# A change to a kernel

A Trainium2 kernel in raw Bass. Each change is traced through the code before it is run; then its result is given, and at the end why.

## The inputs

From the reference program:

~~~python
kernel_name = 'mk_early_fusion_d1_tok_img768_r4_c7b5cc'
~~~

The reference program's inputs, by name, type and shape:

~~~text
x: float32 [4, 64, 112, 112]
txt: float32 [4, 512, 192]
L0_tok_W: float32 [192, 576]
L0_tok_b: float32 [192]
L0_attn_theta: float32 [96]
L0_attn_W_combine: float32 [192, 96]
L0_ffn_w1: float32 [192, 96]
L0_ffn_b1: float32 [96]
L0_ffn_w2: float32 [96, 8]
L0_ffn_b2: float32 [8]
L0_ffn_down_w: float32 [8, 192, 256]
L0_ffn_down_b: float32 [8, 256]
L0_ffn_up_w: float32 [8, 256, 192]
L0_ffn_gamma: float32 [192]
L0_ffn_beta: float32 [192]
~~~

## The kernel

This version passes the check below. Parts that the changes do not touch are left out, as marked.

~~~python
import math
from contextlib import ExitStack
import numpy as np
import concourse.bass as bass
from concourse import mybir
F32 = mybir.dt.float32
F16 = mybir.dt.float16
I32 = mybir.dt.int32
ALU = mybir.AluOpType
ACT = mybir.ActivationFunctionType
AX_X = mybir.AxisListType.X
ds = bass.ds
P = 128
B, C_IN, HW = 4, 64, 112
DIM = 192
# ... lines 16 to 19 left out
T = IMG + TXT
NTOK = B * T
HEADS, DK = 12, 8
GROUPS, LANES = 3, 4
EXPERTS, EXP_D = 8, 256
# ... lines 25 to 35 left out
TILE_IMG = 2 * SIDE
# ... lines 37 to 39 left out
CH = 456
CHUNKS = T // CH
NCHUNK = B * CHUNKS
KT = -(-T // P)
LAST_KEYS = T - (KT - 1) * P
T_PAD = KT * P
# ... lines 46 to 48 left out
ST = 3
SN = ST * P
NSUPER = NTOK // SN
CHUNK_D = EXP_D // P
# ... lines 53 to 59 left out
def wait_apart(engine, sem, value, idle):
    engine.wait_ge(sem, value)
    engine.sem_inc(idle, 1)
class Steps:
    def __init__(self, engine, sem, base=0):
        self.engine, self.sem, self.base, self.n = engine, sem, base, 0
# ... lines 66 to 69 left out
    def settle(self, idle=None):
        if idle is None:
            self.engine.wait_ge(self.sem, self.base + self.n)
        else:
            wait_apart(self.engine, self.sem, self.base + self.n, idle)
def newton_rsqrt(nc, do, y, x, t, ti):
# ... lines 76 to 79 left out
    for _ in range(3):
        do.settle()
        do(nc.vector.scalar_tensor_tensor(t, y, -0.5, y, ALU.mult, ALU.mult))
        do.settle()
        do(nc.vector.tensor_tensor(t, t, x, ALU.mult))
        do.settle()
        do(nc.vector.scalar_tensor_tensor(y, t, 1.5, y, ALU.add, ALU.mult))
def row_stats(nc, do, idle, src, n, rows, stats, mv):
# ... lines 88 to 90 left out
    do.settle(idle)
    for i in range(n):
        do(nc.vector.bn_aggr(mv[0:rows, i, :], stats[0:rows, i, :]))
def row_rstd(nc, do, n, rows, mv, vare, rstd, tmp, tmpi):
    do.settle()
    do(nc.vector.tensor_scalar(vare[0:rows, 0:n], mv[0:rows, 0:n, 1], LN_EPS, None, ALU.add))
    newton_rsqrt(nc, do, rstd[0:rows, 0:n], vare[0:rows, 0:n], tmp[0:rows, 0:n], tmpi[0:rows, 0:n])
    do.settle()
def cos_argument(nc, do, arg, x, k, r):
    do.settle()
    do(nc.vector.tensor_scalar(k, x, 1.0 / (2 * math.pi), ROUND_MAGIC, ALU.mult, ALU.add))
# ... lines 102 to 104 left out
    do(nc.vector.scalar_tensor_tensor(r, k, -TWO_PI_HI, x, ALU.mult, ALU.add))
    do.settle()
    do(nc.vector.scalar_tensor_tensor(r, k, -TWO_PI_LO, r, ALU.mult, ALU.add))
    do.settle()
    do(nc.vector.scalar_tensor_tensor(arg, r, -1.0, r, ALU.mult, ALU.min))
def tokens_phase(nc, x, txt, tok_w, tok_b, theta, ident16, h_s, q_s, kt_s, qt_s):
    with ExitStack() as ctx:
        def sb(name, shape, dt=F32):
            return ctx.enter_context(nc.sbuf_tensor(name, shape, dt))
        def ps(name, shape, dt=F32):
            return ctx.enter_context(nc.psum_tensor(name, shape, dt))
        def sem(name):
            return ctx.enter_context(nc.semaphore(name))
        xband = {k: sb(f"xband_{k}", [P, XROWS, HW]) for k in ("top", "odd", "even")}
        planes = [sb(f"planes{i}", [P, 3, XROWS, SIDE]) for i in range(2)]
        w01 = sb("w01", [P, 3, DIM])
        w2 = sb("w2_taps", [P, 3, DIM])
        bias = sb("tok_bias", [P, DIM])
# ... lines 123 to 126 left out
        h = [sb(f"h{i}", [P, TILES, DIM]) for i in range(RING)]
        h_txt = sb("h_txt", [P, TILES, DIM])
# ... lines 129 to 144 left out
        h_ps = [ps(f"h_ps{i}", [P, TILES, 256]) for i in range(2)]
        k_ps = ps("k_ps", [P, 4, 512], F16)
        q_ps = ps("q_ps", [P, 4, 512], F16)
        consts_loaded = sem("consts_loaded")
        cleared = sem("cleared")
# ... lines 150 to 166 left out
        idle = sem("idle")
# ... lines 168 to 186 left out
        def build_plane(eng, copy, built, b, k, kx, wait):
            if wait:
                loads = b if k == 0 else b * 3 + (k - 1) // 2
                wait_apart(eng, x_loaded[buffer_of(k)], loads * BAND_DMAS + BAND_DMAS, idle)
                wait_apart(eng, conv_done, b * BANDS + max(k + 1, 2), idle)
# ... lines 192 to 197 left out
        def _(sp):
            for kx in range(3):
                for ky, dst in ((0, w01[0:C_IN, kx, :]), (1, w01[C_IN:P, kx, :]), (2, w2[0:C_IN, kx, :])):
                    sp.dma_start(dst, tok_w[ky, kx]).then_inc(consts_loaded, 16)
            sp.dma_start(bias[:], tok_b.partition_broadcast(P)).then_inc(consts_loaded, 16)
            sp.dma_start(theta_sb[:], theta.partition_broadcast(P)).then_inc(consts_loaded, 16)
            sp.dma_start(id16[:], ident16).then_inc(consts_loaded, 16)
            sp.wait_ge(cleared, 6)
            def load_band(b, k, where, built):
                wait_apart(sp, planes_act, b * BANDS + built + 2, idle)
                wait_apart(sp, planes_pool, (b * BANDS + built + 2) * 2, idle)
                rows = x[ds(b, 1)].rearrange("b c (r two) w -> (b c) two r w", two=2)
# ... lines 210 to 215 left out
            with sp.Fori(0, B) as b:
                load_band(b, 0, "top", -1)
                for k in range(1, BANDS):
                    load_band(b, k, buffer_of(k), k - 1 if k > 2 else k - 2)
                    if k == 3:
                        wait_apart(sp, stored[(UNITS - 1) % RING], b * (UNITS // RING * UNIT_STORES) + UNIT_STORES, idle)
                        sp.dma_start(h_txt[:], txt[ds(b, 1)].rearrange("b (t p) d -> p (b t) d", p=P)).then_inc(txt_loaded, 16)
        @block.gpsimd
        def _(pool):
            for k in ("top", "odd", "even"):
                nc.gpsimd.memset(xband[k][:], 0.0).then_inc(cleared, 1)
            for par in range(2):
                nc.gpsimd.memset(planes[par][:, 0, :, 0], 0.0).then_inc(cleared, 1)
# ... lines 229 to 238 left out
        def _(act):
# ... lines 240 to 247 left out
            def expand(b, k):
# ... lines 249 to 251 left out
                hi = q_hi[par][0:rows].rearrange("p t (h d) -> p (t h) d", d=DK).unsqueeze(2)
                lo = q_lo[par][0:rows].rearrange("p t (h d) -> p (t h) d", d=DK).unsqueeze(2)
# ... lines 254 to 256 left out
                for dst, src in ((kf[:, :, 0:2, :], hi), (kf[:, :, 2:4, :], lo), (qf[:, :, 0:4:2, :], hi), (qf[:, :, 1:4:2, :], lo)):
                    nc.scalar.activation(dst, src.broadcast_to(both), ACT.Copy).then_inc(forms_ready, 1)
            def evacuate(b, k):
# ... lines 260 to 267 left out
                for src, dst in ((k_out, kt_s), (q_out, qt_s)):
                    act.dma_start(dst[ds(b, 1), :, :, at:at + tok].rearrange("b p g t -> (b p) g t"),
                                  src[k % RING][:, :, 0:tok]).then_inc(stored[k % RING], 16)
                act.wait_ge(split_ready, n + 1)
                for src, dst in ((h_of(k), h_s), (q[k % RING], q_s)):
                    act.dma_start(dst[ds(b * T + at, tok), :].rearrange("(t p) d -> p t d", p=rows),
# ... lines 274 to 291 left out
        def _(dve):
            pre = Steps(dve, dve_steps)
            nc.vector.memset(w2[C_IN:P, :, :], 0.0).then_inc(cleared, 1)
            pre(nc.vector.memset(half_pi[:], math.pi / 2))
            dve.wait_ge(consts_loaded, 12 * 16)
# ... lines 297 to 299 left out
            dve.sem_inc(planes_act, 2)
            dve.sem_inc(planes_pool, 4)
            dve.sem_inc(conv_done, 2)
            dve.sem_inc(h_evacuated, 2)
            dve.sem_inc(t_evacuated, 2)
            dve.sem_inc(transposed, 2)
            dve.sem_inc(forms_ready, 2 * FORM_STEPS)
            for r in range(RING):
                dve.sem_inc(stored[r], UNIT_STORES)
            dve.sem_inc(theta_arg, 1)
            dve.wait_ge(theta_sin, 1)
            pre(nc.vector.tensor_scalar(cos_theta[:], cos_theta[:], Q_SCALE, None, ALU.mult))
            def front(b, k, do):
                n, par, rows = b * UNITS + k, k % 2, rows_of(k)
                dve.wait_ge(stored[k % RING], (b * (UNITS // RING) + k // RING) * UNIT_STORES + UNIT_STORES)
                if k < BANDS:
                    dve.wait_ge(conv_done, b * BANDS + k + 3)
                    ins = nc.vector.tensor_tensor(h_of(k)[0:rows], h_ps[k % 2][0:rows, :, 0:DIM],
                                                  bias[0:rows].unsqueeze(1).broadcast_to([rows, TILES, DIM]), ALU.add)
# ... lines 319 to 322 left out
                row_stats(nc, do, idle, h_of(k), TILES, rows, stats, mv)
                row_rstd(nc, do, TILES, rows, mv, vare, rstd, tmp, tmpi)
                for t in range(TILES):
                    do(nc.vector.tensor_scalar(normed[0:rows, t, :], h_of(k)[0:rows, t, 0:HALF], mv[0:rows, t, 0:1],
                                               rstd[0:rows, t:t + 1], ALU.subtract, ALU.mult))
                cos_argument(nc, do, arg[par][0:rows], normed[0:rows], rounds[0:rows], rest[0:rows])
                do.settle()
                dve.sem_inc(arg_ready, 1)
            def back(b, k, do):
                n, par, rows = b * UNITS + k, k % 2, rows_of(k)
                dve.wait_ge(sine_ready, n + 1)
                do(nc.vector.tensor_tensor(q[k % RING][0:rows], sine[par][0:rows],
                                           cos_theta[0:rows].unsqueeze(1).broadcast_to([rows, TILES, HALF]), ALU.mult))
# ... lines 336 to 341 left out
                dve.sem_inc(split_ready, 1)
# ... lines 343 to 359 left out
        def _(pe):
            pe.wait_ge(consts_loaded, 12 * 16)
            pe.wait_ge(cleared, 6)
            def convolve(b, k):
# ... lines 364 to 366 left out
                for t in range(TILES):
                    for m in range(6):
                        oy, kx, w = m // 3, m % 3, (w01, w2)[m // 3]
                        at = (2 * t + oy) * SIDE
                        plane = planes[k % 2][:, kx].rearrange("p r c -> p (r c)")
                        last = nc.tensor.matmul(h_ps[k % 2][0:TILE_IMG, t, 0:DIM], plane[:, at:at + TILE_IMG], w[:, kx, :],
                                                start=(m == 0), stop=(m == 5))
                last.then_inc(conv_done, 1)
            def transpose(b, k):
# ... lines 376 to 378 left out
                for form, out in ((k_form, k_ps), (q_form, q_ps)):
                    for t in range(TILES):
                        for g in range(GROUPS):
                            last = nc.tensor.transpose(out[:, g, t * rows:(t + 1) * rows],
                                                       form[par][0:rows, t, g * P:(g + 1) * P], id16[0:rows, 0:rows])
                last.then_inc(transposed, 1)
# ... lines 385 to 392 left out
class ExpertWeights:
    def __init__(self, nc, ctx):
        def sb(name, shape, dt=F32):
            return ctx.enter_context(nc.sbuf_tensor(name, shape, dt))
        self.comb = sb("comb", [P, DIM])
        self.den = sb("den_select_sb", [P, P])
# ... lines 399 to 401 left out
        self.unscale = sb("unscale", [P, 2])
        self.b1 = sb("b1_sb", [HALF, 1])
        self.w2 = sb("w2_sb", [HALF + 1, EXPERTS])
        self.down_bias = sb("down_bias", [P, EXPERTS * CHUNK_D])
# ... lines 406 to 412 stand in the diff
    SCORE_BUFS = 3
    E_SCALE = 1.0 / (Q_SCALE * Q_SCALE * math.sqrt(DK))
    K_BUF, Q_BUF, V_BUF = GROUPS * T_PAD, UNITS_T * CH, KT * HALF
    with ExitStack() as ctx:
        def sb(name, shape, dt=F32):
            return ctx.enter_context(nc.sbuf_tensor(name, shape, dt))
        def ps(name, shape, dt=F32):
            return ctx.enter_context(nc.psum_tensor(name, shape, dt))
        def sem(name):
            return ctx.enter_context(nc.semaphore(name))
        keys = sb("keys", [P, 2 * K_BUF], F16)
        queries = sb("queries", [P, 2 * Q_BUF], F16)
# ... lines 425 to 431 stand in the diff
        cleared = sem("att_cleared")
        keys_loaded = sem("keys_loaded")
        values_loaded = sem("values_loaded")
        queries_loaded = sem("queries_loaded")
        scores_ready = sem("scores_ready")
        probs_ready = sem("probs_ready")
# ... lines 438 to 447 stand in the diff
        top, low = sb("w_top", [P, 2]), sb("w_low", [P, 2])
        all_tops = sb("w_all_tops", [P, 2 * P])
        exponent, scale_bits = sb("w_exponent", [P, 2], I32), sb("w_scale_bits", [P, 2], I32)
        comb_cleared = sem("comb_cleared")
        consts_loaded = sem("consts_loaded_e")
        stage_loaded = sem("stage_loaded")
        top_ready = sem("top_ready")
# ... lines 455 to 460 stand in the diff
            return (c + 1) * (KT * GROUPS) + AHEAD
        @block.sync
        def _(sp):
            sp.wait_ge(cleared, CLEARS)
            def load_batch(b):
                par = b % 2
                kdst = keys[:, par * K_BUF:(par + 1) * K_BUF].rearrange("p (g t) -> p g t", g=GROUPS)
                sp.dma_start(kdst[:, :, 0:T], kt_s[b]).then_inc(keys_loaded, 16)
                wait_apart(sp, keys_loaded, (b + 1) * 16, idle)
                vdst = values[:, par * V_BUF:(par + 1) * V_BUF].rearrange("p (t d) -> p t d", d=HALF)
                full = (KT - 1) * P
                sp.dma_start(vdst[:, 0:KT - 1, :],
                             q_s[b * T:b * T + full, :].rearrange("(t p) d -> p t d", p=P)).then_inc(values_loaded, 16)
                sp.dma_start(vdst[0:LAST_KEYS, KT - 1, :], q_s[b * T + full:(b + 1) * T, :]).then_inc(values_loaded, 16)
                wait_apart(sp, values_loaded, (b + 1) * 32, idle)
            def load_queries(c):
                buf = (c % 2) * Q_BUF
                for j in range(LANES):
                    lane = slice(32 * j, 32 * j + 32)
                    dst = queries[lane, ds(buf, Q_BUF)].rearrange("p (g j t) -> p g j t", g=GROUPS, j=LANES)[:, :, j, :]
                    src = qt_s[ds(c // CHUNKS, 1), lane].rearrange("b p g t -> (b p) g t")[:, :, ds(c % CHUNKS * CH, CH)]
# ... lines 482 to 490 stand in the diff
                    sp.dma_start(stage[rows, k, 0:GATE_AT].rearrange("p (e d) -> p e d", e=EXPERTS),
                                 down_w[:, features, :].rearrange("e p d -> p e d")).then_inc(stage_loaded, 16)
                    sp.dma_start(stage[rows, k, GATE_AT:STACK], w1[features, :]).then_inc(stage_loaded, 16)
                def const(dst, src):
                    sp.dma_start(dst, src).then_inc(consts_loaded, 16)
                sp.wait_ge(comb_cleared, 1)
                for j in range(LANES):
                    for g in range(GROUPS):
                        at, row = 32 * j + DK * g, (LANES * g + j) * DK
                        const(weights.comb[at:at + DK, :], w_combine[row:row + DK, :])
                const(weights.den[:], den_select)
                const(weights.id16[:], ident16)
                const(weights.b1[:], b1.rearrange("(p a) -> p a", a=1))
                const(weights.w2[0:HALF, :], w2)
                const(weights.w2[HALF:HALF + 1, :], b2.rearrange("(a e) -> a e", a=1))
                const(weights.down_bias[:], down_b)
                const(weights.up[:], up_w.rearrange("e (c p) h -> p (e c) h", c=CHUNK_D))
                const(weights.gamma[:], gamma.partition_broadcast(P))
                const(weights.beta[:], beta.partition_broadcast(P))
                sp.wait_ge(top_ready, 1)
                sp.dma_start(max_s, top[:]).then_inc(top_stored, 16)
                sp.wait_ge(top_stored, 16)
                sp.dma_start(all_tops[:], max_s.rearrange("p r -> (p r)").partition_broadcast(P)).then_inc(tops_loaded, 16)
# ... lines 514 to 518 left out
            for b in range(B):
                if 1 <= b < B - 1:
                    load_batch(b + 1)
                with sp.Fori(b * CHUNKS + 2, min((b + 1) * CHUNKS + 2, NCHUNK)) as c:
                    wait_apart(sp, pv_done, chunk_done(c - 2), idle)
                    load_queries(c)
                    store_out(c - 2)
            sp.sem_inc(queries_loaded, Q_DMAS)
            sp.sem_inc(keys_loaded, 16)
            store_out(NCHUNK - 2)
            store_out(NCHUNK - 1)
            sp.wait_ge(consts_loaded, N_CONSTS * 16)
        @block.vector
        def _(dve):
            def split_weights():
# ... lines 534 to 543 left out
                do(nc.vector.scalar_tensor_tensor(top[:], low[:], -1.0, top[:], ALU.mult, ALU.max))
                do.settle()
                dve.sem_inc(top_ready, 1)
# ... lines 547 to 551 left out
                do(nc.vector.tensor_scalar(exponent[:], exponent[:], -1.0, 254.0 + W_EXPONENT, ALU.mult, ALU.add))
                do.settle()
                do(nc.vector.tensor_scalar(scale_bits[:], exponent[:], float(MAX_SCALE_BITS), float(1 << 23), ALU.min, ALU.mult))
                do.settle()
                do(nc.vector.tensor_scalar(weights.unscale[:].bitcast(I32), scale_bits[:], -1.0,
                                           float((254 - Y_SCALE_LOG2) << 23), ALU.mult, ALU.add))
                scale = scale_bits[:].bitcast(F32)
                for i, part in enumerate(parts):
                    do(nc.vector.tensor_scalar(weights.w_hi[:, :, part], stage[:, :, part], scale[:, i:i + 1], None, ALU.mult))
                do.settle()
                for i, part in enumerate(parts):
# ... lines 563 to 571 stand in the diff
                    strips = v_tile[i][0:rows, g * P:(g + 1) * P].rearrange("p (j x) -> p j x", x=32)
                    ones.append(nc.vector.memset(strips[:, :, 3 * DK + g], Q_SCALE))
# ... lines 574 to 588 stand in the diff
            def place_values(n, tile, rows, start):
                wait_apart(pool, pv_done, n * GROUPS + (AHEAD - GROUPS), idle)
                dst = v_tile[tile][0:rows].rearrange("p (g r) -> p g r", r=VROW)[:, :, 0:P]
                dst = dst.rearrange("p g (j x) -> p g j x", x=32)[:, :, :, 0:DK]
                src = values[0:rows, ds(start, HALF)].rearrange("p (g j d) -> p g j d", g=GROUPS, j=LANES)
                nc.gpsimd.tensor_copy(dst, src).then_inc(v_ready, 1)
            with pool.Fori(0, NCHUNK) as c:
                buf = (c // CHUNKS % 2) * V_BUF
                wait_apart(pool, values_loaded, (c // CHUNKS) * 32 + 32, idle)
# ... lines 598 to 602 left out
        def _(act):
            nc.scalar.preload_act_table(ACT.Exp)
            def exps(n):
                for k in range(HEAD_PAIRS):
# ... lines 607 to 609 left out
                    nc.scalar.activation(probs[:, PAIR * k:PAIR * (k + 1), :], scores[k % SCORE_BUFS][:, :, 0:CH],
                                         ACT.Exp, scale=E_SCALE).then_inc(probs_ready, 1)
            with act.Fori(0, NCHUNK) as c:
# ... lines 613 to 617 left out
        def _(pe):
            def score(k, key_at, query_at):
                for m in range(PAIR):
                    u = PAIR * k + m
                    last = nc.tensor.matmul(scores[k % SCORE_BUFS][:, m, 0:CH], keys[:, ds(key_at + (u // LANES) * T_PAD, P)],
                                            queries[:, ds(query_at + u * CH, CH)], start=True, stop=True)
                last.then_inc(scores_ready, 1)
            def weigh(g, tile, par, stop):
                for j in range(LANES):
                    at = g * P + 32 * j
                    last = nc.tensor.matmul(out_ps[32 * j:32 * j + 32, par, 0:CH], v_tile[tile][:, at:at + 32],
                                            probs[:, LANES * g + j, :], start=False, stop=stop)
                last.then_inc(pv_done, 1)
            def key_tile(n, here, after, tile, par, stop=False):
                for g in range(GROUPS):
                    for k in (2 * g, 2 * g + 1):
                        pe.wait_ge(probs_ready, n * HEAD_PAIRS + (k + 1))
                        ahead = k + SCORE_BUFS
                        score(ahead % HEAD_PAIRS, *(here if ahead < HEAD_PAIRS else after))
# ... lines 637 to 642 stand in the diff
            for k in range(SCORE_BUFS):
                score(k, 0, 0)
            with pe.Fori(0, NCHUNK // 2) as m:
                for par in range(2):
# ... lines 647 to 662 stand in the diff
        def ps(name, shape, dt=F32):
            return ctx.enter_context(nc.psum_tensor(name, shape, dt))
# ... lines 665 to 674 stand in the diff
        hid = sb("hid", [HALF + 1, SN])
        logit = sb("logit", [P, ST, EXPERTS])
        expo = sb("expo", [P, ST, EXPERTS])
        route = sb("route", [P, ST, 2 * EXPERTS])
        top = sb("top", [P, ST, EXPERTS])
        pick = sb("pick", [P, ST, EXPERTS])
        left = sb("left", [P, ST, 2 * EXPERTS])
        gates = [sb(f"gates{i}", [P, ST, EXPERTS]) for i in range(2)]
        s1, s2 = sb("s1", [P, ST]), sb("s2", [P, ST])
        zt = [sb(f"zt{i}", [P, CHUNK_D, SN]) for i in range(2)]
        moe = [sb(f"moe{i}", [P, ST, DIM]) for i in range(2)]
        fin = [sb(f"fin{i}", [P, ST, DIM]) for i in range(2)]
        stats = sb("stats_e", [P, ST, 6])
        mv = sb("mv_e", [P, ST, 2])
# ... lines 689 to 695 stand in the diff
        cleared = sem("cleared_e")
        loaded = [sem(f"loaded{i}") for i in range(2)]
        pre_mm = sem("pre_mm")
        pre_act = sem("pre_act")
        pre_dve = sem("pre_dve")
        down_done = sem("down_done")
        z_ready = sem("z_ready")
# ... lines 703 to 709 stand in the diff
        block = ctx.enter_context(nc.Block())
        def all_supertiles(eng, body):
            body(0, 0, 0, False, True)
            with eng.Fori(0, NSUPER // 2 - 1) as i:
                body(i * 2 + 1, 1, i, True, True)
                body(i * 2 + 2, 0, i + 1, True, True)
            body(NSUPER - 1, 1, NSUPER // 2 - 1, True, False)
# ... lines 717 to 731 stand in the diff
                    load_next(i * 2 + par, par)
                    store(i * 2 + par, par)
            for par in range(2):
                store(NSUPER - 2 + par, par)
            for par in range(2):
# ... lines 737 to 778 stand in the diff
            copy_yt(0, 0)
            gate_hidden(0)
            gate_exp(0)
            all_supertiles(act, body)
        @block.vector
        def _(dve):
            nc.vector.memset(hid[HALF:HALF + 1, :], 1.0).then_inc(cleared, 1)
            do = Steps(dve, dve_steps)
            do(nc.vector.memset(route[:], -1.0))
# ... lines 788 to 820 stand in the diff
                                               ALU.subtract, ALU.mult))
# ... lines 822 to 828 stand in the diff
                nc.vector.tensor_tensor(logit[:], lg, s1[:].unsqueeze(2).broadcast_to([P, ST, EXPERTS]),
                                        ALU.subtract).then_inc(pre_dve, 1)
            def gate_top2(s, par):
                wide = [P, ST, EXPERTS]
                dve.wait_ge(pre_act, s * 3 + 3)
                do(nc.vector.tensor_reduce(s1[:], expo[:], AX_X, ALU.add))
                do.settle()
                do(nc.vector.reciprocal(s2[:], s1[:]))
                do.settle()
                do(nc.vector.tensor_tensor(route[:, :, 0:EXPERTS], expo[:], s2[:].unsqueeze(2).broadcast_to(wide), ALU.mult))
                do.settle(idle)
                for t in range(ST):
                    do(nc.vector.max(top[:, t, :], route[:, t, 0:EXPERTS]))
                do.settle()
                do(nc.vector.tensor_copy(pick[:, :, 0:2], top[:, :, 0:2]))
                do.settle(idle)
# ... lines 845 to 847 left out
                do(nc.vector.tensor_tensor(top[:], route[:, :, 0:EXPERTS], left[:, :, 0:EXPERTS], ALU.subtract))
                do.settle()
                do(nc.vector.tensor_reduce(s1[:], top[:], AX_X, ALU.add))
                do.settle()
                do(nc.vector.tensor_scalar(s1[:], s1[:], GATE_EPS, None, ALU.add))
                do.settle()
                do(nc.vector.reciprocal(s2[:], s1[:]))
                do.settle()
                do(nc.vector.tensor_tensor(gates[par][:], top[:], s2[:].unsqueeze(2).broadcast_to(wide), ALU.mult))
                do.settle()
# ... lines 858 to 913 stand in the diff
                for w, k in parts:
                    last = nc.tensor.matmul(out, w[:, k, columns], yt[par][:, k, :], start=((w, k) == parts[0]),
# ... lines 916 to 922 stand in the diff
                                                   weights.id16[:])
                last.then_inc(pre_mm, 1)
            def gate_hidden(s, par):
                pe.wait_ge(pre_act, s * 3 + 1)
                times_y(pre_ps[0:HALF, 0, 0:SN], par, slice(GATE_AT, STACK)).then_inc(pre_mm, 1)
            def gate_logits(s):
                pe.wait_ge(pre_act, s * 3 + 2)
                for t in range(ST):
                    last = nc.tensor.matmul(pre_ps[:, 1, t * EXPERTS:(t + 1) * EXPERTS], hid[:, t * P:(t + 1) * P], weights.w2[:],
                                            start=True, stop=True)
                last.then_inc(pre_mm, 1)
            def go_down(s, par, e):
                pe.wait_ge(z_ready, s * EXPERTS + (e + 1))
                for c in range(CHUNK_D):
                    at = (e * CHUNK_D + c) * P
                    last = times_y(z_ps[e % 2][:, c, 0:SN], par, slice(at, at + P))
# ... lines 939 to 970 stand in the diff
            all_supertiles(pe, body)
def fusion_kernel(nc, x, txt, tok_w, tok_b, theta, w_combine, w1, b1, w2, b2, down_w, down_b, up_w, gamma, beta,
                  ident16, den_select, out):
    h_s = nc.dram_tensor("h_scratch", (NTOK, DIM), F32).ap()
# ... lines 975 to 988 stand in the diff
        j, r = divmod(m, 32)
        g = r // DK if r < GROUPS * DK else min(r - GROUPS * DK, 0)
        select[32 * j + GROUPS * DK + g, m] = 1.0
    return select
def kernel(**inputs):
# ... lines 994 to 996 left out
    arrays = {
        "x": given["x"],
        "txt": given["txt"],
        "tok_w": np.ascontiguousarray(given["L0_tok_W"].reshape(DIM, C_IN, 3, 3).transpose(2, 3, 1, 0)),
        "tok_b": given["L0_tok_b"],
        "theta": given["L0_attn_theta"],
        "w_combine": np.ascontiguousarray(given["L0_attn_W_combine"].T),
        "w1": given["L0_ffn_w1"],
        "b1": given["L0_ffn_b1"],
        "w2": given["L0_ffn_w2"],
        "b2": given["L0_ffn_b2"],
        "down_w": given["L0_ffn_down_w"],
# ... lines 1009 to 1011 left out
        "beta": given["L0_ffn_beta"],
        "ident16": np.eye(P, dtype=np.float16),
        "den_select": _denominator_rows(),
# ... lines 1015 to 1017 left out
    for name, a in arrays.items():
        in_maps[f"in_{name}"] = a
        args.append(nc.dram_tensor(f"in_{name}", a.shape, mybir.dt.from_np(a.dtype), kind="ExternalInput").ap())
    args.append(nc.dram_tensor("out_0", (B, T, DIM), F32, kind="ExternalOutput").ap())
# ... lines 1022 to 1024 left out
~~~

## The check

Each version is built for the chip and then run in the instruction-level simulator with its race detector on. The run must end, and the outputs must be finite and agree with the reference within bounds. A version can fail by a data race, a semaphore race, a deadlock, NaN or inf, wrong values, a read of memory that it has not written, or a refusal by the build. The simulator fills memory that was never written with NaN and refuses most reads of bytes that still belong to an earlier tile.

## Change 1, to the kernel above

~~~diff
--- before.py
+++ after.py
@@ -406,7 +406,7 @@
         self.up = sb("up", [P, EXPERTS * CHUNK_D, DIM])
         self.gamma = sb("gamma_sb", [P, DIM])
         self.beta = sb("beta_sb", [P, DIM])
-def attention_phase(nc, q_s, kt_s, qt_s, ot_s, weights, max_s, w_combine, den_select, ident16, w1, b1, w2, b2, down_w,
+def attention_phase(nc, q_s, kt_s, qt_s, at_s, weights, max_s, w_combine, den_select, ident16, w1, b1, w2, b2, down_w,
                     down_b, up_w, gamma, beta):
     UNITS_T = GROUPS * LANES
     HEAD_PAIRS = UNITS_T // PAIR
@@ -425,7 +425,9 @@
         values = sb("values", [P, 2 * V_BUF])
         v_tile = [sb(f"v_tile{i}", [P, GROUPS * VROW]) for i in range(3)]
         probs = sb("probs", [P, UNITS_T, CH])
+        sums = sb("sums", [P, 2, CH])
         out_sb = sb("out_sb", [P, 2 * CH])
+        rden = sb("rden", [P, CH])
         zeros = sb("zeros", [P, CH], F16)
         scores = [ps(f"scores{i}", [P, PAIR, 512]) for i in range(SCORE_BUFS)]
         out_ps = ps("out_ps", [P, 2, 512])
@@ -438,10 +440,12 @@
         pv_done = sem("pv_done")
         v_ready = sem("v_ready")
         out_evacuated = sem("out_evacuated")
+        den_spread = sem("den_spread")
+        out_ready = sem("out_ready")
         out_stored = sem("out_stored")
         idle = sem("idle_a")
         AHEAD = 4
-        CLEARS = 8
+        CLEARS = 9
         Q_DMAS = LANES * 16
         stage = sb("w_stage", [P, FORMS, STACK])
         largest, smallest = sb("w_largest", [P, 2, FORMS]), sb("w_smallest", [P, 2, FORMS])
@@ -455,6 +459,7 @@
         top_stored = sem("top_stored")
         tops_loaded = sem("tops_loaded")
         split_steps = sem("split_steps")
+        divide_steps = sem("divide_steps")
         N_CONSTS = LANES * GROUPS + 9
         block = ctx.enter_context(nc.Block())
         def chunk_done(c):
@@ -482,9 +487,9 @@
                     sp.dma_start(dst, src).then_inc(queries_loaded, 16)
                 wait_apart(sp, queries_loaded, c * Q_DMAS + Q_DMAS, idle)
             def store_out(c):
-                wait_apart(sp, out_evacuated, c + 3, idle)
-                sp.dma_start(ot_s[:, ds(c * CH, CH)], out_sb[:, ds(c % 2 * CH, CH)]).then_inc(out_stored, 16)
-                wait_apart(sp, out_stored, c * 16 + 48, idle)
+                wait_apart(sp, out_ready, c + 3, idle)
+                sp.dma_start(at_s[:, ds(c * CH, CH)], out_sb[:, ds(c % 2 * CH, CH)]).then_inc(out_stored, 16)
+                wait_apart(sp, out_stored, c * 16 + 64, idle)
             def load_weights():
                 for k, row, feature, n in STACK_ROWS:
                     rows, features = slice(row, row + n), slice(feature, feature + n)
@@ -563,9 +568,10 @@
                     do(nc.vector.scalar_tensor_tensor(weights.w_lo[:, :, part], stage[:, :, part], scale[:, i:i + 1],
                                                       weights.w_hi[:, :, part], ALU.mult, ALU.subtract))
                 do.settle()
+            nc.vector.memset(sums[:], 1.0).then_inc(cleared, 1)
             for buf in (queries, keys, zeros, *v_tile):
                 nc.vector.memset(buf[:], 0.0).then_inc(cleared, 1)
-            dve.wait_ge(cleared, 6)
+            dve.wait_ge(cleared, 7)
             ones = []
             for i, rows in ((0, P), (1, P), (2, LAST_KEYS)):
                 for g in range(GROUPS):
@@ -574,15 +580,25 @@
             ones[-2].then_inc(cleared, 1)
             ones[-1].then_inc(cleared, 1)
             dve.sem_inc(out_evacuated, 2)
-            dve.sem_inc(out_stored, 32)
+            dve.sem_inc(out_stored, 48)
+            dve.sem_inc(out_ready, 1)
             dve.sem_inc(pv_done, AHEAD)
             nc.vector.memset(weights.comb[:], 0.0).then_inc(comb_cleared, 1)
             split_weights()
+            def divide(done, par):
+                dve.wait_ge(den_spread, done + 1)
+                dve.wait_ge(out_stored, done * 16 + 16)
+                nc.vector.reciprocal(rden[:], out_ps[:, par, 0:CH]).then_inc(divide_steps, 1)
+                dve.wait_ge(divide_steps, done + 1)
+                nc.vector.tensor_tensor(out_sb[:, par * CH:(par + 1) * CH], sums[:, par, :], rden[:],
+                                        ALU.mult).then_inc(out_ready, 1)
+                dve.wait_ge(out_ready, done + 2)
             with dve.Fori(0, NCHUNK // 2) as m:
                 for par in range(2):
+                    divide(m * 2 + par, 1 - par)
                     dve.wait_ge(pv_done, chunk_done(m * 2 + par))
-                    dve.wait_ge(out_stored, m * 32 + (par * 16 + 16))
-                    nc.vector.tensor_copy(out_sb[:, par * CH:(par + 1) * CH], out_ps[:, par, 0:CH]).then_inc(out_evacuated, 1)
+                    nc.vector.tensor_copy(sums[:, par, :], out_ps[:, par, 0:CH]).then_inc(out_evacuated, 1)
+            divide(NCHUNK, 1)
         @block.gpsimd
         def _(pool):
             pool.wait_ge(cleared, CLEARS)
@@ -637,6 +653,9 @@
                     if g == 0:
                         pe.wait_ge(v_ready, n + 1)
                     weigh(g, tile, par, stop and g == GROUPS - 1)
+            def spread_denominators(chunks, par):
+                pe.wait_ge(out_evacuated, chunks + 2)
+                nc.tensor.matmul(out_ps[:, par, 0:CH], weights.den[:], sums[:, par, :], start=True, stop=True).then_inc(den_spread, 1)
             pe.wait_ge(cleared, CLEARS)
             pe.wait_ge(keys_loaded, 16)
             pe.wait_ge(queries_loaded, Q_DMAS)
@@ -647,16 +666,21 @@
                     c = m * 2 + par
                     k_buf, q_buf = (m // (CHUNKS // 2) % 2) * K_BUF, par * Q_BUF
                     next_k, next_q = ((c + 1) // CHUNKS % 2) * K_BUF, (1 - par) * Q_BUF
-                    pe.wait_ge(out_evacuated, c + 1)
+                    pe.wait_ge(out_ready, c + 1)
                     nc.tensor.matmul(out_ps[:, par, 0:CH], zeros[:, 0:P], zeros[:], start=True, stop=False)
                     with pe.Fori(0, PAIRS) as i:
                         at = k_buf + i * (2 * P)
                         key_tile(c * KT + i * 2, (at, q_buf), (at + P, q_buf), 0, par)
                         key_tile(c * KT + i * 2 + 1, (at + P, q_buf), (at + 2 * P, q_buf), 1, par)
+                    pe.wait_ge(consts_loaded, N_CONSTS * 16)
+                    spread_denominators(c, 1 - par)
                     pe.wait_ge(queries_loaded, c * Q_DMAS + 2 * Q_DMAS)
                     pe.wait_ge(keys_loaded, ((c + 1) // CHUNKS) * 16 + 16)
                     key_tile(c * KT + KT - 1, (k_buf + (KT - 1) * P, q_buf), (next_k, next_q), 2, par, stop=True)
-def experts_phase(nc, h_s, ot_s, weights, out):
+            spread_denominators(NCHUNK, 1)
+def experts_phase(nc, h_s, at_s, weights, out):
+    UP_RING = 4
+    UPS = EXPERTS * ST
     with ExitStack() as ctx:
         def sb(name, shape, dt=F32):
             return ctx.enter_context(nc.sbuf_tensor(name, shape, dt))
@@ -665,10 +689,9 @@
         def sem(name):
             return ctx.enter_context(nc.semaphore(name))
         h_in = [sb(f"h_in{i}", [P, ST, DIM]) for i in range(2)]
-        ot = [sb(f"ot{i}", [P, SN]) for i in range(2)]
-        rden = sb("rden", [P, SN])
-        att = sb("att", [P, SN])
+        att = [sb(f"att{i}", [P, SN]) for i in range(2)]
         h2 = [sb(f"h2_{i}", [P, ST, DIM]) for i in range(2)]
+        h2_beta = [sb(f"h2_beta{i}", [P, ST, DIM]) for i in range(2)]
         y = [sb(f"y{i}", [P, ST, DIM]) for i in range(2)]
         y_parts = sb("y_parts", [P, ST, 2 * DIM], F16)
         yt = [sb(f"yt{i}", [P, FORMS, SN], F16) for i in range(2)]
@@ -689,7 +712,7 @@
         vare, rstd, tmp = (sb(n, [P, ST]) for n in ("vare_e", "rstd_e", "tmp_e"))
         tmpi = sb("tmpi_e", [P, ST], I32)
         z_ps = [ps(f"z_ps{i}", [P, CHUNK_D, 512]) for i in range(2)]
-        up_ps = ps("up_ps", [P, 4, 256])
+        up_ps = ps("up_ps", [P, UP_RING, 256])
         pre_ps = ps("pre_ps", [P, 2, 512])
         pre_half = pre_ps[:].rearrange("p b x -> p (b x)").bitcast(F16).rearrange("p (k x) -> p k x", x=512)
         pre_tiles = pre_ps[:].rearrange("p b (t x) -> p (b t) x", x=256)
@@ -703,7 +726,8 @@
         up_done = sem("up_done")
         added = sem("added")
         fin_ready = sem("fin_ready")
-        pool_steps = sem("pool_steps")
+        beta_added = sem("beta_added")
+        fin_steps = sem("fin_steps")
         stored = [sem(f"out_stored{i}") for i in range(2)]
         dve_steps = sem("dve_steps_e")
         idle = sem("idle_e")
@@ -717,15 +741,15 @@
         @block.sync
         def _(sp):
             def load(s, par):
-                sp.dma_start(ot[par][:], ot_s[:, ds(s * SN, SN)]).then_inc(loaded[par], 16)
+                sp.dma_start(att[par][:], at_s[:, ds(s * SN, SN)]).then_inc(loaded[par], 16)
                 sp.dma_start(h_in[par][:], h_s[ds(s * SN, SN), :].rearrange("(t p) d -> p t d", p=P)).then_inc(loaded[par], 16)
             load(0, 0)
             load(1, 1)
             def load_next(s, par):
-                wait_apart(sp, pre_dve, s * 3 + 3, idle)
+                wait_apart(sp, pre_dve, s * 2 + 2, idle)
                 load(s + 2, par)
             def store(s, par):
-                wait_apart(sp, pool_steps, s * 3 + 3, idle)
+                wait_apart(sp, fin_steps, s * 2 + 2, idle)
                 sp.dma_start(out[ds(s * SN, SN), :].rearrange("(t p) d -> p t d", p=P), fin[par][:]).then_inc(stored[par], 16)
             with sp.Fori(0, NSUPER // 2 - 1) as i:
                 for par in range(2):
@@ -737,42 +761,53 @@
                 sp.wait_ge(stored[par], (NSUPER // 2) * 16 + 16)
         @block.gpsimd
         def _(pool):
-            def finish(s, par, *_):
-                wide = [P, ST, DIM]
+            wide = [P, ST, DIM]
+            def add_beta(s, par):
+                wait_apart(pool, pre_dve, s * 2 + 2, idle)
+                nc.gpsimd.tensor_tensor(h2_beta[par][:], h2[par][:], weights.beta[:].unsqueeze(1).broadcast_to(wide),
+                                        ALU.add).then_inc(beta_added, 1)
+            def finish(s, par):
                 wait_apart(pool, fin_ready, s + 1, idle)
                 nc.gpsimd.tensor_tensor(fin[par][:], fin[par][:], weights.gamma[:].unsqueeze(1).broadcast_to(wide),
-                                        ALU.mult).then_inc(pool_steps, 1)
-                wait_apart(pool, pool_steps, s * 3 + 1, idle)
-                nc.gpsimd.tensor_tensor(fin[par][:], fin[par][:], weights.beta[:].unsqueeze(1).broadcast_to(wide),
-                                        ALU.add).then_inc(pool_steps, 1)
-                wait_apart(pool, pool_steps, s * 3 + 2, idle)
-                nc.gpsimd.tensor_tensor(fin[par][:], fin[par][:], h2[par][:], ALU.add).then_inc(pool_steps, 1)
-            all_supertiles(pool, finish)
+                                        ALU.mult).then_inc(fin_steps, 1)
+                wait_apart(pool, fin_steps, s * 2 + 1, idle)
+                wait_apart(pool, beta_added, s + 1, idle)
+                nc.gpsimd.tensor_tensor(fin[par][:], fin[par][:], h2_beta[par][:], ALU.add).then_inc(fin_steps, 1)
+            def body(s, par, m, has_prev, has_next):
+                if has_prev:
+                    finish(s - 1, 1 - par)
+                if has_next:
+                    if has_prev:
+                        wait_apart(pool, fin_steps, s * 2, idle)
+                    add_beta(s + 1, 1 - par)
+            add_beta(0, 0)
+            all_supertiles(pool, body)
+            finish(NSUPER - 1, 1)
         @block.scalar
         def _(act):
             nc.scalar.preload_act_table(ACT.Gelu)
             def copy_yt(s, par):
-                act.wait_ge(pre_mm, s * 5 + 3)
+                act.wait_ge(pre_mm, s * 4 + 2)
                 nc.scalar.activation(yt[par][:], pre_half[:, 0:FORMS, 0:SN], ACT.Copy).then_inc(pre_act, 1)
             def gate_hidden(s):
-                act.wait_ge(pre_mm, s * 5 + 4)
+                act.wait_ge(pre_mm, s * 4 + 3)
                 nc.scalar.activation(hid[0:HALF, :], pre_ps[0:HALF, 0, 0:SN], ACT.Gelu,
                                      bias=weights.b1[:, 0:1], scale=weights.unscale[0:HALF, 1:2]).then_inc(pre_act, 1)
             def gate_exp(s):
-                act.wait_ge(pre_dve, s * 3 + 4)
+                act.wait_ge(pre_dve, s * 2 + 3)
                 nc.scalar.activation(expo[:], logit[:], ACT.Exp).then_inc(pre_act, 1)
             def body(s, par, m, has_prev, has_next):
                 for e in range(EXPERTS):
                     act.wait_ge(down_done, s * EXPERTS + (e + 1))
-                    act.wait_ge(up_done, s * EXPERTS + (e + 1))
+                    act.wait_ge(up_done, s * UPS + (e + 1) * ST)
                     for c in range(CHUNK_D):
                         col = e * CHUNK_D + c
                         last = nc.scalar.activation(zt[e % 2][:, c, :], z_ps[e % 2][:, c, 0:SN], ACT.Gelu,
                                                     bias=weights.down_bias[:, col:col + 1], scale=weights.unscale[:, 0:1])
                     last.then_inc(z_ready, 1)
-                    if has_next and e == 5:
+                    if has_next and e == 3:
                         copy_yt(s + 1, 1 - par)
-                    if has_next and e == 6:
+                    if has_next and e == 4:
                         gate_hidden(s + 1)
                 if has_next:
                     gate_exp(s + 1)
@@ -788,33 +823,31 @@
             do(nc.vector.memset(pick[:], -1.0))
             dve.sem_inc(pre_dve, 1)
             dve.sem_inc(z_ready, 2)
-            dve.sem_inc(up_done, 2)
-            dve.sem_inc(added, 1)
+            dve.sem_inc(up_done, 2 * ST)
+            dve.sem_inc(added, UP_RING)
             dve.sem_inc(stored[0], 16)
             dve.sem_inc(stored[1], 16)
-            def attention_out(s, par):
-                dve.wait_ge(pre_mm, s * 5 + 1)
-                do(nc.vector.reciprocal(rden[:], pre_ps[:, 0, 0:SN]))
-                do.settle()
-                nc.vector.tensor_tensor(att[:], ot[par][:], rden[:], ALU.mult).then_inc(pre_dve, 1)
             def residual(s, par):
-                dve.wait_ge(pre_mm, s * 5 + 2)
+                dve.wait_ge(pre_mm, s * 4 + 1)
                 do(nc.vector.tensor_tensor(h2[par][:], pre_tiles[:, 0:ST, 0:DIM], h_in[par][:], ALU.add))
+            def norm(par):
                 row_stats(nc, do, idle, h2[par], ST, P, stats, mv)
-            def norm(par):
                 row_rstd(nc, do, ST, P, mv, vare, rstd, tmp, tmpi)
                 for t in range(ST):
                     last = nc.vector.tensor_scalar(y[par][:, t, :], h2[par][:, t, :], mv[:, t, 0:1], rstd[:, t:t + 1],
                                                    ALU.subtract, ALU.mult)
                     do(last)
+            def split_y(par):
                 do.settle()
                 do(nc.vector.tensor_scalar(y_parts[:, :, 0:DIM], y[par][:], float(1 << Y_SCALE_LOG2), None, ALU.mult))
                 do.settle()
                 nc.vector.scalar_tensor_tensor(y_parts[:, :, DIM:2 * DIM], y[par][:], float(1 << Y_SCALE_LOG2),
                                                y_parts[:, :, 0:DIM], ALU.mult, ALU.subtract).then_inc(pre_dve, 1)
-            def norm_out(par, m):
+            def norm_out_stats(s, par):
+                dve.wait_ge(added, (s + 1) * UPS + UP_RING)
                 row_stats(nc, do, idle, moe[par], ST, P, stats, mv)
                 row_rstd(nc, do, ST, P, mv, vare, rstd, tmp, tmpi)
+            def norm_out(par, m):
                 dve.wait_ge(stored[par], m * 16 + 16)
                 for t in range(ST):
                     do(nc.vector.tensor_scalar(fin[par][:, t, :], moe[par][:, t, :], mv[:, t, 0:1], rstd[:, t:t + 1],
@@ -822,7 +855,7 @@
                 do.settle()
                 dve.sem_inc(fin_ready, 1)
             def gate_logits(s):
-                dve.wait_ge(pre_mm, s * 5 + 5)
+                dve.wait_ge(pre_mm, s * 4 + 4)
                 lg = pre_ps[:, 1, 0:ST * EXPERTS].rearrange("p (t e) -> p t e", e=EXPERTS)
                 do(nc.vector.tensor_reduce(s1[:], lg, AX_X, ALU.max))
                 do.settle()
@@ -858,56 +891,57 @@
             LN_STEPS = 2 * ST + 1 + 11
             GATE_STEPS = 3 + ST + 1 + ST + 5
             OUT_STEPS = LN_STEPS + ST
-            PRE_STEPS = 1 + 1 + LN_STEPS + ST + 1 + 1 + GATE_STEPS
-            SUPER_STEPS = EXPERTS * ST + OUT_STEPS + PRE_STEPS
+            PRE_STEPS = 1 + LN_STEPS + ST + 1 + 1 + GATE_STEPS
+            SUPER_STEPS = OUT_STEPS + PRE_STEPS
             start_steps = 2 + PRE_STEPS
             def body(s, par, m, has_prev, has_next):
                 nonlocal do
                 do = Steps(dve, dve_steps, start_steps + s * SUPER_STEPS - (OUT_STEPS if has_prev else 0))
                 for e in range(EXPERTS):
-                    dve.wait_ge(up_done, s * EXPERTS + (e + 3))
                     do.settle()
                     for t in range(ST):
+                        r = e * ST + t
+                        dve.wait_ge(up_done, s * UPS + (r + 1 + 2 * ST))
+                        if e:
+                            dve.wait_ge(added, s * UPS + (r + 1 - ST + UP_RING))
                         so_far = moe[par][:, t, :] if e else y[par][:, t, :]
-                        do(nc.vector.scalar_tensor_tensor(moe[par][:, t, :], up_ps[:, t, 0:DIM], gates[par][:, t, e:e + 1],
-                                                          so_far, ALU.mult, ALU.add))
-                    do.settle()
-                    dve.sem_inc(added, 1)
-                    if has_prev and e == 0:
+                        nc.vector.scalar_tensor_tensor(moe[par][:, t, :], up_ps[:, r % UP_RING, 0:DIM],
+                                                       gates[par][:, t, e:e + 1], so_far, ALU.mult, ALU.add).then_inc(added, 1)
+                    if has_next and e == 0:
+                        if has_prev:
+                            dve.wait_ge(beta_added, s)
+                        residual(s + 1, 1 - par)
+                    if has_next and e == 1:
+                        norm(1 - par)
+                    if has_next and e == 2:
+                        split_y(1 - par)
+                    if has_prev and e == 4:
+                        norm_out_stats(s - 1, 1 - par)
+                    if has_prev and e == 5:
                         norm_out(1 - par, m + par - 1)
-                    if has_next and e == 1:
-                        dve.wait_ge(loaded[1 - par], (m + par + 1) * 32)
-                        attention_out(s + 1, 1 - par)
-                    if has_next and e == 2:
-                        if has_prev:
-                            dve.wait_ge(pool_steps, s * 3)
-                        residual(s + 1, 1 - par)
-                    if has_next and e == 3:
-                        norm(1 - par)
                     if has_next and e == 6:
                         gate_logits(s + 1)
                 if has_next:
                     gate_top2(s + 1, 1 - par)
                     assert do.n == SUPER_STEPS - (0 if has_prev else OUT_STEPS)
             dve.wait_ge(loaded[0], 32)
-            attention_out(0, 0)
             residual(0, 0)
             norm(0)
+            split_y(0)
             gate_logits(0)
             gate_top2(0, 0)
             assert do.n == start_steps
             all_supertiles(dve, body)
+            norm_out_stats(NSUPER - 1, 1)
             norm_out(1, NSUPER // 2 - 1)
         @block.tensor
         def _(pe):
             pe.wait_ge(cleared, 1)
-            def denominators(s, par):
-                pe.wait_ge(pre_dve, s * 3 + 1)
-                nc.tensor.matmul(pre_ps[:, 0, 0:SN], weights.den[:], ot[par][:], start=True, stop=True).then_inc(pre_mm, 1)
-            def project(s):
-                pe.wait_ge(pre_dve, s * 3 + 2)
+            def project(s, par):
+                pe.wait_ge(pre_dve, s * 2 + 1)
                 for t in range(ST):
-                    last = nc.tensor.matmul(pre_tiles[:, t, 0:DIM], att[:, t * P:(t + 1) * P], weights.comb[:], start=True, stop=True)
+                    last = nc.tensor.matmul(pre_tiles[:, t, 0:DIM], att[par][:, t * P:(t + 1) * P], weights.comb[:],
+                                            start=True, stop=True)
                 last.then_inc(pre_mm, 1)
             def times_y(out, par, columns):
                 parts = [(w, k) for w in (weights.w_hi, weights.w_lo) for k in range(FORMS)]
@@ -916,7 +950,7 @@
                                             stop=((w, k) == parts[-1]))
                 return last
             def transpose_y(s):
-                pe.wait_ge(pre_dve, s * 3 + 3)
+                pe.wait_ge(pre_dve, s * 2 + 2)
                 for k in range(FORMS):
                     for t in range(ST):
                         last = nc.tensor.transpose(pre_half[:, k, t * P:(t + 1) * P], y_parts[:, t, k * P:(k + 1) * P],
@@ -939,32 +973,30 @@
                 last.then_inc(down_done, 1)
             def go_up(s, e):
                 pe.wait_ge(z_ready, s * EXPERTS + (e + 3))
-                pe.wait_ge(added, s * EXPERTS + (e + 1))
                 for t in range(ST):
+                    r = e * ST + t
+                    pe.wait_ge(added, s * UPS + (r + 1))
                     for c in range(CHUNK_D):
-                        last = nc.tensor.matmul(up_ps[:, t, 0:DIM], zt[e % 2][:, c, t * P:(t + 1) * P],
+                        last = nc.tensor.matmul(up_ps[:, r % UP_RING, 0:DIM], zt[e % 2][:, c, t * P:(t + 1) * P],
                                                 weights.up[:, e * CHUNK_D + c, :], start=(c == 0), stop=(c == CHUNK_D - 1))
-                last.then_inc(up_done, 1)
+                    last.then_inc(up_done, 1)
             def body(s, par, m, has_prev, has_next):
                 go_down(s, par, 0)
                 for e in range(EXPERTS):
                     if e + 1 < EXPERTS:
                         go_down(s, par, e + 1)
-                    go_up(s, e)
                     if has_next and e == 0:
                         pe.wait_ge(loaded[1 - par], (m + par + 1) * 32)
-                        denominators(s + 1, 1 - par)
-                    if has_next and e == 2:
-                        project(s + 1)
+                        project(s + 1, 1 - par)
+                    go_up(s, e)
+                    if has_next and e == 3:
+                        transpose_y(s + 1)
                     if has_next and e == 4:
-                        transpose_y(s + 1)
+                        gate_hidden(s + 1, 1 - par)
                     if has_next and e == 5:
-                        gate_hidden(s + 1, 1 - par)
-                    if has_next and e == 6:
                         gate_logits(s + 1)
             pe.wait_ge(loaded[0], 32)
-            denominators(0, 0)
-            project(0)
+            project(0, 0)
             transpose_y(0)
             gate_hidden(0, 0)
             gate_logits(0)
@@ -975,14 +1007,14 @@
     q_s = nc.dram_tensor("q_scratch", (NTOK, HALF), F32).ap()
     kt_s = nc.dram_tensor("keys_scratch", (B, P, GROUPS, T), F16).ap()
     qt_s = nc.dram_tensor("queries_scratch", (B, P, GROUPS, T), F16).ap()
-    ot_s = nc.dram_tensor("attention_scratch", (P, NTOK), F32).ap()
+    at_s = nc.dram_tensor("attention_scratch", (P, NTOK), F32).ap()
     tokens_phase(nc, x, txt, tok_w, tok_b, theta, ident16, h_s, q_s, kt_s, qt_s)
     max_s = nc.dram_tensor("largest_weights_scratch", (P, 2), F32).ap()
     with ExitStack() as ctx:
         weights = ExpertWeights(nc, ctx)
-        attention_phase(nc, q_s, kt_s, qt_s, ot_s, weights, max_s, w_combine, den_select, ident16, w1, b1, w2, b2, down_w,
+        attention_phase(nc, q_s, kt_s, qt_s, at_s, weights, max_s, w_combine, den_select, ident16, w1, b1, w2, b2, down_w,
                         down_b, up_w, gamma, beta)
-        experts_phase(nc, h_s, ot_s, weights, out.rearrange("b t d -> (b t) d"))
+        experts_phase(nc, h_s, at_s, weights, out.rearrange("b t d -> (b t) d"))
 def _denominator_rows():
     select = np.zeros((P, P), np.float32)
     for m in range(P):
~~~

### Trace

1. The hunks in order.
- Attention scratch is renamed `ot_s` to `at_s`. New SBUF buffers are `sums` [P,2,456] and `rden`. `CLEARS` goes 8 to 9. New semaphores are `den_spread`, `out_ready` and `divide_steps`.
- `store_out` waits on `out_ready` and on a shifted `out_stored`.
- DVE clears `sums`, gains `divide`, and copies `out_ps` into `sums`.
- PE gains `spread_denominators` and a wait on `consts_loaded`. The zeroing matmul now waits on `out_ready`.
- Experts: `att` is doubled and loaded by DMA, `h2_beta` is added, and `up_ps` becomes a ring of four 256-float slots with counts per tile.
- `pre_dve` goes 3 to 2 per supertile and `pre_mm` 5 to 4. Pool adds beta early. The DVE and PE stages are rearranged and step constants changed.

2. Clears. `sums`, queries, keys, zeros and three `v_tile` buffers give 7 increments, matching `wait_ge(cleared, 7)`. The two `ones` increments give 9. PE waits 9, so `sums[:, 1, :]` holds 1.0 before its first read.

3. Chunk 0: PE waits `out_ready` 1 (the base) and zeroes bank 0. After the pair loop it waits all constants: 12 comb DMAs plus 9 others are 21 = `N_CONSTS`. It then waits `out_evacuated` 2 (base) and writes bank 1 from `den` and ones. Each `den` column has a 1, so the reciprocal is of 1.0. `divide(0, 1)` waits `den_spread` 1 and `divide_steps` 1, and raises `out_ready` to 2. DVE then copies bank 0 to `sums[:, 0]`, raising `out_evacuated` to 3.

4. Chunk 1: zeroing bank 1 waits `out_ready` 2, after the reciprocal. Spreading chunk 0 waits `out_evacuated` 3 and writes bank 0, while bank 1 accumulates. Does its `start=True` destroy the open group? The zero region is only the written bank, so no.

5. Stores: `store_out(0)` waits `out_ready` 3, which is base 1 plus `divide(0)` and `divide(1)`. After store 0 `out_stored` is 64, as waited. `divide(3, 0)` reuses `out_sb[0]` after 3*16+16 = 64. At the end `divide(NCHUNK, 1)` raises `out_ready` to NCHUNK+2, matching store NCHUNK-1. Could SP block PE? At iteration c SP loads queries c before its store, and that store needs only the spread inside chunk c-1, which precedes PE's wait for queries c. No cycle appears.

6. Space: `sums` and `rden` add 5472 bytes. With `T` = 3648 inferred from 8 chunks of 456, the main attention buffers and weights come to about 193 KB against about 208 KiB. Experts add a net 1536 bytes to a smaller set. Eight PSUM banks remain in use.

7. Pre-stage counts. `pre_dve` has base 1 and gains one each in `split_y` and `gate_logits`. `project(s)` waits 2s+1, the base or the increment of `gate_logits(s-1)`, which has then read `pre_ps`; `transpose_y` and `add_beta` wait 2s+2, `gate_exp` waits 2s+3: each of these three follows its producer. `pre_mm` 4s+1 through 4s+4 are project, transpose, hidden, logits. DVE lost its `loaded` wait for `h_in`. PE waits the full 32 per buffer load before `project`, whose increment `residual` waits on, so the order carries over.

8. Pool: `finish(s-1)` ends with `fin_steps` 2s, waited before `add_beta(s+1)` overwrites the same `h2_beta`. `residual(s+1)` waits `beta_added` s, so `h2` of s-1 has been read. The store waits 2s+2. These close.

9. Step counts: residual 1, LN 18, normalize 3, split 1, logits 1, plus `GATE_STEPS`. That equals `PRE_STEPS`. The expert sums no longer use `do`, and `SUPER_STEPS` drops them. The assertion holds in body 0 and in later bodies.

10. Middle experts: ACT's `copy_yt` at e=3 follows PE's transpose, which follows `split_y` in DVE's e=2. `gate_hidden` at e=4 and logits at e=5 follow in the same order on PE. `zt[e % 2]` is reused at real `up_done` 3(e-1), after `go_up(e-2)`. No circular wait appears. Old `gates` reads are covered by `norm_out_stats` waiting for all 24 additions of s-1.

11. Ring bytes: PE waits `added >= s * UPS + (r + 1)`, with base 4. Rounds 0 to 3 start at once, and r=4 waits for one real addition, freeing slot 0. DVE waits `up_done >= s * UPS + (r + 1 + 2 * ST)` with base 6, so it reads r after r+1 real completions. For e>0 its accumulator wait covers round r-3. At r=23 the same arithmetic holds. Slot reuse is ordered byte for byte.

12. Ring banks: are the slots in separate banks? `up_ps` is [P,4,256] fp32: one slot is 1024 bytes, so slots 0 and 1 fill the first 2 KiB bank, slots 2 and 3 the second. At s=0, PE finishes r=0 and raises `up_done` to 7. DVE may then run `scalar_tensor_tensor` on slot 0. PE's r=1 wait is `added >= 2`, met by base 4, so its matmuls write slot 1 at that time.

13. Does another wait separate them? Between rounds 0 and 1 PE has only that `added` wait. DVE does not wait for `up_done` 8 before reading r=0. Both touch all 128 partitions, hence the same bank and quadrants. The Trainium skill's PSUM page says a TensorE write and a VectorE read of one bank and quadrant at once raise a collision even at disjoint columns, and must be guarded by bank.

14. The removed form raised `up_done` after all three tiles and waited `added` after all three reads, which kept the engines apart. The new pattern recurs: r=2 against r=3, r=4 against r=5. The attention banks stay apart because adjacent chunks use opposite banks and the waits of steps 3 and 4, with DVE's `pv_done` wait before the copy, order the spread, the reciprocal, the copy, the zeroing matmul and the accumulating matmuls on one bank.

15. Weighing: counts, shapes and waits agree elsewhere. The fault met first is the unordered PE write to slot 1 and DVE read of slot 0 in supertile 0, expert 0. Its byte ranges are disjoint, so the remaining doubt is whether the detector judges at bank level. The forecast is a PSUM bank conflict reported as a data race.

Verdict before the run: it fails with a data race (chance of passing: 36 in 100).

### Result

The version failed with a data race.

~~~text
PsumBankConflict: PSUM bank conflict (core 0): DVE READ(up_ps) and the earlier PE WRITE(up_ps) both use PSUM bank 4, partitions 0-31, and nothing orders them: the earlier instruction is PE instruction #23835 and engine DVE is only synchronized with PE instructions through #23833.
Prior Instruction I-6416 :  PE Matmult out=[dt.float32@up_ps_set+256:[[1024, 128], [1, 192]]] in=[dt.float32@up_set+192:[[3072, 128], [1, 192]], dt.float32@zt0_set+512:[[768, 128], [1, 128]]] start_tensor_calc=False stop_tensor_calc=True tile_size=(128, 128) tile_position=(0, 0)  update:S[up_done]++1
Current Instruction I-5315 : DVE TensorScalarPtr wait:S[up_done]>=7 out=[dt.float32@moe0_set:[[576, 128], [1, 192]]] in=[dt.float32@up_ps_set:[[1024, 128], [1, 192]], dt.float32@gates0_set:[[24, 128], [1, 1]], dt.float32@y0_set:[[576, 128], [1, 192]]] op0=AluOpType.mult reverse0=False op1=AluOpType.add reverse1=False apply_transpose=False is_tensor_scalar_addr=False is_scalar_tensor_tensor=True is_tensor_tensor_scan=False negate_second_output=False  update:S[added]++1
~~~

## Trying a fix

Step 12 found this: PE #23835 is round 1's second matmul (`up_ps_set+256`), while DVE reads slot 0 after `up_done` >= 7, synchronized only through #23833. Each round needs its own bank; eight banks are taken, so the same two banks must hold two slots.

~~~diff
--- before.py
+++ after.py
@@ -680,5 +680,5 @@
             spread_denominators(NCHUNK, 1)
 def experts_phase(nc, h_s, at_s, weights, out):
-    UP_RING = 4
+    UP_RING = 2
     UPS = EXPERTS * ST
     with ExitStack() as ctx:
@@ -713,5 +713,5 @@
         tmpi = sb("tmpi_e", [P, ST], I32)
         z_ps = [ps(f"z_ps{i}", [P, CHUNK_D, 512]) for i in range(2)]
-        up_ps = ps("up_ps", [P, UP_RING, 256])
+        up_ps = ps("up_ps", [P, UP_RING, 512])
         pre_ps = ps("pre_ps", [P, 2, 512])
         pre_half = pre_ps[:].rearrange("p b x -> p (b x)").bitcast(F16).rearrange("p (k x) -> p k x", x=512)
~~~

Slots 0 and 1 now fill one bank each. With base 2, round r on PE waits until round r-2 was read, so the bank it writes is free. The accumulator and norm waits use `UP_RING` and keep their meaning; 24 rounds are a multiple of 2, and PSUM stays at eight banks. The tighter ring adds no visible cycle, since DVE's waits on PE name earlier work. A fault later in the reordered expert stages remains the doubt. Chance of passing: 87 in 100.

The patched version passed the check.

The run confirms that, with `UP_RING = 2` and 512-float slots, the check passes; the patched version was not run on a chip. The patch cures the fault: each slot fills a bank, and PE's existing `added` wait covers the last read of it. It gives up two of the ring's four slots, so PE may run at most two rounds ahead of DVE instead of four; the counts per tile stay. The try's sentence that each round needs its own bank is too strict: four slots could stay in the two banks if PE and DVE both waited for all slots of a bank.

## Why change 1 failed

The deciding rule comes from the Trainium skill's PSUM page: accesses of two engines must be kept apart by bank and quadrant, even for disjoint columns.

A chip meets the fault when the accesses overlap: the page reports `PSUM_COLLISION`, status 1004 and wrong data for colliding reads. This kernel was not run on a chip.

The trace in hindsight. The forecast was right. Step 12 decided it, and steps 13 and 14 hold: no other wait separates the pair, and the removed code gave that order. Step 6 rests partly on left-out constants ("`T` = 3648 inferred"). The doubt in step 15, "whether the detector judges at bank level", is settled: it does. The later pairs of step 14, such as r=2 against r=3, fall in different banks in the patched version.

To carry over. When a change makes two engines wait per slot of a PSUM buffer, compute the slot size against the 2 KiB bank. If slots share a bank and a quadrant, check that the waits of the two engines keep them apart on all slots there, not only on their own bytes.
